# Gated masked cross-attention block followed by an int8-quantised gated feed-forward

A Trainium2 kernel in raw Bass, and a series of changes to it. Each change is traced through the code, then its result is given.

Each of the five engines runs its own program in one `nc.Block()`, and the only order between engines is the semaphores that the code raises and waits for by hand. For eight batches, PE makes scores, products with V and output projections in PSUM, Act takes the exponentials, DVE takes maxima and adds the gated residual into `x_rows`, Pool normalises the rows of the first seven into `v_all`, and SP moves data. The feed-forward part then runs in four rounds of 512 rows and six chunks of hidden features. DVE and Pool share the products of gate and up, and a global maximum sets the scale before the down projection. Buffers of different phases share the bytes of `arena`, and `Chain` counts one engine's own increments so that it can wait for its earlier results.

## The inputs

The reference program's inputs, by name, type and shape:

~~~text
x: float32 [8, 256, 256]
ctx_1024: float32 [8, 256, 256]
mask_BxS2_bf1: bool [8, 256]
mask_BxSxS2_bf1: bool [8, 256, 256]
g_xattn: float32 [1]
g_ffn: float32 [1]
L0_xattn_Wq: float32 [256, 256]
L0_xattn_Wk: float32 [256, 256]
L0_xattn_Wv: float32 [256, 256]
L0_xattn_Wo: float32 [256, 256]
L0_xattn_bo: float32 [256]
L0_ffn_clip_x: float32 [1]
L0_ffn_clip_down: float32 [1]
L0_ffn_w_gate: float32 [704, 256]
L0_ffn_w_up: float32 [704, 256]
L0_ffn_w_down: float32 [256, 704]
~~~

## The kernel

This version passes the check below. Parts that the changes do not touch are left out, as marked.

~~~python
from contextlib import ExitStack
import concourse.bass as bass
from concourse import mybir
P = 128
ALU = mybir.AluOpType
ACT = mybir.ActivationFunctionType
AX = mybir.AxisListType
F32 = mybir.dt.float32
BF16 = mybir.dt.bfloat16
U8 = mybir.dt.uint8
MAGIC = 12582912.0
QMAX = 127.0
MASKED = 1e30
EPS = 1e-5
class Chain:
    def __init__(self, engine, sem):
        self.engine, self.sem, self.base, self.n = engine, sem, 0, 0
    def then(self, instruction):
        instruction.then_inc(self.sem, 1)
        self.n += 1
        return self.base + self.n
    def wait(self):
        self.engine.wait_ge(self.sem, self.base + self.n)
    def step(self, instruction):
        self.then(instruction)
        self.wait()
    def loop(self, i, per_iteration):
        self.before = self.base + self.n
        self.per = per_iteration
        self.base, self.n = self.before + i * per_iteration, 0
    def end(self, iterations):
        assert self.n == self.per, (self.n, self.per)
        self.base, self.n = self.before + iterations * self.per, 0
def flamingo_block(nc, x, ctx_in, mask_rows, mask_full, g_xattn, g_ffn, Wq, Wk, Wv, Wo, bo,
                   clip_x, clip_down, w_gate, w_up, w_down, out):
    B, S, E = x.shape
    I = w_gate.shape[0]
    H = 16
    D = E // H
    EC = E // P
    QC = S // P
    NT = B * QC
    T = B * S
    IC = -(-I // P)
    ILAST = I - (IC - 1) * P
    GROUPS = H // 4
    TERM_GROUPS = ((0, 3, 0), (3, 2, 1), (5, 1, 2))
    HI, MID, LO = (0, 2), (1, 1), (2, 0)
    KR = 6 * D
    KM = KR + 2
    HH = H // 2
    NCH = 4
    CW = T // NCH
    CT = CW // P
    PE_AT = {("pv", 3): H + 1, "max_tr": 1, ("back", 3): H + 3, ("pv", 0): 5, "att_tr": H + 5, "out": H + 7,
             ("pv", 1): 9, "next_max_tr": 9, ("back", 0): 11, ("pv", 2): 13, ("back", 1): 13, ("back", 2): H}
    DVE_AT = {("rec", 0): 12, ("div", 0): 13, ("rec", 1): 14, ("div", 1): 14, ("rec", 2): H, ("div", 2): H + 1,
              ("div", 3): H + 5, ("rec", 3): H + 4, "residual": H + 8, ("stats", 0): H + 10, ("stats", 1): H + 11,
              "means": H + 12}
    ACT_AT = {("ot", 3): H + 1, "max": 1, ("ot", 0): 7, "att": H + 5, ("ot", 1): 11, "next_max": 9, ("ot", 2): 13}
    POOL_CHUNKS, DVE_CHUNKS = (1, 4), (0, 2, 3, 5)
    SCALE = float(D) ** -0.5
    assert E == 2 * P and S == 2 * P and D == 16 and CW == 512
    scratch = nc.dram_tensor("qk_parts", (B, 2, 3, E, S), BF16).ap()
# ... lines 65 to 67 left out
    with ExitStack() as stack:
        def sb(name, shape, dt=F32):
            return stack.enter_context(nc.sbuf_tensor(name, shape, dt))
        def pb(name, shape, dt=F32):
            return stack.enter_context(nc.psum_tensor(name, shape, dt))
        def sem(name):
            return stack.enter_context(nc.semaphore(name))
# ... lines 75 to 128 left out
        used = [0]
        def part(size, first=False):
            used[0] = size if first else used[0] + size
            assert used[0] <= 8192
            return arena[:, used[0] - size:used[0]]
# ... lines 134 to 136 left out
        ctx_t = part(2 * EC * S).rearrange("p (a n) -> p a n", a=2)
        parts = part(2 * 2 * 3 * EC * S // 2).bitcast(BF16).rearrange("p (a w k n) -> p a w k n", a=2, w=2, k=3)
        resid = sb("resid", [P, 2, 2, EC * S])
        o_t = part(2 * S, True).rearrange("p (a s) -> p a s", a=2)
        att = part(2 * QC * E).rearrange("p (a c e) -> p a c e", a=2, c=QC)
        att_t = part(EC * S).rearrange("p (c s) -> p c s", c=EC)
        xq = part(2 * CT * E, True).rearrange("p (a t e) -> p a t e", a=2, t=CT)
        xq_b = part(CT * E // 2).bitcast(BF16).rearrange("p (t e) -> p t e", t=CT)
        xq_t = part(EC * T // 2).bitcast(BF16).rearrange("p (c t) -> p c t", c=EC)
        silu = part(3 * CW).rearrange("p (a t) -> p a t", a=3)
        up_scaled = part(CW)
        h_round = wgu_rows[:].rearrange("p g c e -> p (g c e)").rearrange(
            "p (a c t) -> p a c t", a=CT, c=IC)
# ... lines 150 to 191 left out
        poison_sum, x_over_scale, last_hat = sem("poison_sum"), sem("x_over_scale"), sem("last_hat")
        xq_ready, xq_tr, xq_t_ready = sem("xq_ready"), sem("xq_tr"), sem("xq_t_ready")
        pool_h_done, up_copied, pool_x = sem("pool_h_done"), sem("up_copied"), sem("pool_x")
        gate_done, up_done, silu_done, h_done = sem("gate_done"), sem("up_done"), sem("silu_done"), sem("h_done")
        pad_zero, h_scale_ready = sem("pad_zero"), sem("h_scale_ready")
        y_rounded, y_free, hq_ready = sem("y_rounded"), sem("y_free"), sem("hq_ready")
        down_done, y_scaled, x2_stored = sem("down_done"), sem("y_scaled"), sem("x2_stored")
        out_last, summed = sem("out_last"), sem("summed")
        dve_chain, pool_chain = sem("dve_chain"), sem("pool_chain")
        G, CLIP, TG, EXPC, SIG = (scal[:, n:n + 2] for n in (0, 2, 4, 6, 8))
        AMAX, S_X, INV_X, HMAX, S_H, INV_H, OUT_S, PSUM_, PALL, TMP, TMP2 = (scal[:, n:n + 1] for n in range(10, 21))
        block = stack.enter_context(nc.Block())
        def tiles(b):
            return slice(QC * b, QC * b + QC) if isinstance(b, int) else bass.ds(b * QC, QC)
        def tile(t):
            return slice(t, t + 1) if isinstance(t, int) else bass.ds(t, 1)
        def at_head(places, h, b, p, first=False, ahead=True):
            return [(what, b - 1, 1 - p) if at >= H else (what, b, p) for what, at in places.items()
                    if at == h + H and not first or at == h and (ahead or "next" not in what)]
        def leftover(places):
            return [what for what, at in sorted(places.items(), key=lambda x: x[1]) if at >= H]
        def w_load(queue, n, w):
            queue.dma_start(w_rows[:, n], w.rearrange("(c p) e -> p c e", p=P)).then_inc(w_in[n], 16)
        def ctx_load(queue, b):
            if b >= 2:
                queue.wait_ge(ct_done, b - 1)
            queue.dma_start(ctx_rows[:, b % 2], ctx_dram[:, tiles(b)]).then_inc(c_in[b % 2], 16)
        def product_free(n, c):
            if c in POOL_CHUNKS:
                return pool_h_done, 2 * n + (c // 3 + 1)
            return h_done, 4 * n + (DVE_CHUNKS.index(c) + 1)
        def hats(n):
            return v_all[:, n * CT:(n + 1) * CT].rearrange("p t e -> p (t e)")
        def alone(engine):
            engine.sem_inc(carrier, 1)
        def pairs(engine, first, last, step):
            with engine.Fori(0, (last - first + 1) // 2) as i:
                step(i * 2 + first, first % 2, i)
                step(i * 2 + (first + 1), 1 - first % 2, i)
        @block.sync
        def _(sp):
            def x_load(b):
                if b >= 2:
                    sp.wait_ge(x_in[b % 2], 16 * (b // 2))
                sp.dma_start(x_rows[:, tiles(b)], x_dram[:, tiles(b)]).then_inc(x_in[b % 2], 16)
            for p in range(2):
                sp.sem_inc(parts_out[p], 16)
# ... lines 239 to 251 left out
            for g, w in enumerate((w_gate, w_up)):
                sp.dma_start(wgu_rows[:, g, 0:IC - 1],
                              w[0:(IC - 1) * P].rearrange("(c p) e -> p c e", p=P)).then_inc(ffn_w_in, 16)
                sp.dma_start(wgu_rows[0:ILAST, g, IC - 1], w[(IC - 1) * P:I]).then_inc(ffn_w_in, 16)
            sp.dma_start(wd_rows[:], w_down.rearrange("(c p) i -> p c i", p=P)).then_inc(ffn_w_in, 16)
            for b in range(5, B):
# ... lines 258 to 267 left out
            def max_rows(b, p, half):
                sp.wait_ge(mp_done, 2 * b + half + 1)
                for k in range(2):
                    sp.dma_start(q_st[KR + k:KR + k + 1, p, HH * half:HH * half + HH],
                                 max_parts[:, half, k]).then_inc(max_in[half], 16)
# ... lines 273 to 286 left out
            for p in range(2):
                sp.wait_ge(parts_out[p], 16 + 16 * B // 2)
            def step(b, p, i=None, ahead=True, after=True):
                max_rows(b, p, 1)
                if after:
                    sp.wait_ge(s_done, H * b + HH)
                    stack_load(b + 2, p, 0)
                if ahead:
                    max_rows(b + 1, 1 - p, 0)
                if after:
                    sp.wait_ge(s_done, H * b + H)
                    stack_load(b + 2, p, 1)
            step(0, 0)
            step(1, 1)
            pairs(sp, 2, 5, step)
            step(6, 0, after=False)
            step(7, 1, ahead=False, after=False)
            sp.wait_ge(scale_ready, 1)
            for b in range(B - 1):
                sp.wait_ge(x2_done, b + 1)
                sp.dma_start(out_dram[:, tiles(b)], x_rows[:, tiles(b)]).then_inc(x2_stored, 16)
            sp.wait_ge(out_last, 1)
            sp.dma_start(out_dram[:, tiles(B - 1)], x_rows[:, tiles(B - 1)]).then_inc(stored, 16)
            sp.wait_ge(stored, 16)
            sp.wait_ge(summed, 16 * (B - 1))
        @block.gpsimd
        def _(pool):
            chain = Chain(pool, pool_chain)
            pool.memset(ident_f[:], 0.0).then_inc(idents, 1)
            pool.memset(ident_b[:], 0.0).then_inc(idents, 1)
            pool.wait_ge(idents, 2)
# ... lines 318 to 321 left out
            pool.sem_inc(rs2_ready, 1)
            pool.memset(wd_t[ILAST:P, IC - 1], 0.0).then_inc(pad_zero, 1)
            pool.wait_ge(pad_zero, 1)
            def rstd(y, var, v, t, out):
# ... lines 326 to 333 left out
                return pool.tensor_tensor(out, y, t, ALU.mult)
            def project_rstd(b, p, i=None):
                pool.wait_ge(stats_done, b + 1)
                rstd(rs1[:, p], mv1[:, p, :, 1], newton[:, 0], newton[:, 1], rs1[:, p]).then_inc(rstd_done, 1)
            def lo_parts(b, p):
                for w in range(2):
                    pool.wait_ge(mid_done, 2 * b + w + 1)
                    pool.tensor_tensor(parts[:, p, w, LO[w]], resid[:, p, w], parts[:, p, w, MID[w]],
                                       ALU.subtract).then_inc(lo_done, 1)
            def project(b, p, i=None):
                project_rstd(b + 3, 1 - p)
                lo_parts(b, p)
# ... lines 346 to 356 left out
            def v_copy(b, p):
                alone(pool)
                pool.tensor_copy(v_cur[:, p, :, :, 0:D],
                                 v_all[:, tiles(b)].rearrange("p c (h d) -> p c h d", h=H)).then_inc(v_ready, 1)
            def max_split(b, half):
                pool.wait_ge(mf_done, 2 * b + half + 1)
# ... lines 363 to 366 left out
            def second_rstd(b):
                pool.wait_ge(means_done, b + 1)
                alone(pool)
                rstd(newton[:, 2], mv2_now[:, :, 1], newton[:, 0], newton[:, 1], rs2[:, tiles(b)]).then_inc(rs2_ready, 1)
            def hat(b):
                pool.wait_ge(v_ready, b + 1)
                pool.wait_ge(rs2_ready, b + 2)
                for c in range(QC):
                    t = tile(b * QC + c)
                    done = pool.tensor_scalar(v_all[:, t].squeeze(1), x_rows[:, t].squeeze(1), mv2_now[:, c, 0:1],
                                              rs2[:, t], ALU.subtract, ALU.mult)
                done.then_inc(hat_done, 1)
            def step(b, p, i=None, first=False, early=False, ahead=True):
                if not first:
                    pool.wait_ge(max_in[1], 32 * b)
                max_split(b, 1)
                pool.tensor_tensor(x_rows[:, tiles(b)], x_rows[:, tiles(b)],
                                   tg_bo[:].unsqueeze(1).to_broadcast([P, QC, E]), ALU.add
                                   ).then_inc(x_res_ready, 1)
                if ahead:
                    if not first:
                        pool.wait_ge(pv_done, GROUPS * b)
                    v_copy(b + 1, 1 - p)
                if not early:
                    hat(b - 2)
                if ahead:
                    pool.wait_ge(max_in[0], 32 * (b + 1))
                    max_split(b + 1, 0)
                if not first:
                    second_rstd(b - 1)
# ... lines 397 to 401 left out
            pool.wait_ge(v_stored, B + 1)
            pool.wait_ge(consts, 1)
            v_copy(0, 0)
            pool.wait_ge(tg_ready, 1)
            step(0, 0, first=True, early=True)
            step(1, 1, early=True)
            for b in range(2, B - 1):
                step(b, b % 2)
            step(7, 1, ahead=False)
            hat(B - 2)
            second_rstd(B - 1)
            pool.wait_ge(rs2_ready, B + 1)
            pool.wait_ge(pv_done, GROUPS * B)
            pool.memset(h_all[ILAST:P, IC - 1], 0.0).then_inc(pad_zero, 1)
            pool.wait_ge(pad_zero, 2)
            def over_scale(n):
                pool.tensor_scalar(xq[:, n % 2].rearrange("p t e -> p (t e)"), hats(n), INV_X, MAGIC, ALU.mult, ALU.add
                                   ).then_inc(pool_x, 1)
            pool.wait_ge(scale_ready, 1)
            pool.wait_ge(last_hat, 1)
            pool.wait_ge(xq_ready, 1)
            over_scale(2)
            for n in range(NCH):
                for m, c in enumerate(POOL_CHUNKS):
                    pool.wait_ge(silu_done, n * IC + c + 4)
                    pool.wait_ge(up_copied, 2 * n + m + 1)
                    pool.tensor_tensor(h_all[:, c, n * CW:(n + 1) * CW], up_scaled[:], silu[:, 1], ALU.mult
                                       ).then_inc(pool_h_done, 1)
                    if n == 0 and m == 0:
                        pool.wait_ge(xq_ready, 2)
                        over_scale(3)
            pool.wait_ge(x2_stored, 16 * (B - 1))
            for b in range(B - 1):
                pool.wait_ge(y_scaled, b + 5)
                pool.dma_start(out_dram[:, tiles(b)], v_all[:, tiles(b)], accum_op=ALU.add).then_inc(summed, 16)
        @block.scalar
        def _(act):
            ctx_load(act, 0)
            w_load(act, 1, Wk)
            w_load(act, 2, Wv)
            act.dma_start(mask_u8[:], mask_full.rearrange("b (c p) s -> p (b c) s", p=P)).then_inc(mask_in, 16)
# ... lines 443 to 453 left out
            def xt_copy(b, p):
                act.wait_ge(xt_done, b + 1)
                act.activation(xn_t[:, p], bank_b[:, p], ACT.Copy).then_inc(xn_t_ready, 1)
            def project(b, p, j, ahead=True, pieces=(0, 0, 0)):
                for w, done in enumerate((q_done, k_done)):
                    act.wait_ge(done, b + 1)
                    if w == 0:
                        act.wait_ge(parts_out[p], 16 * j + 16)
                    act.activation(parts[:, p, w, HI[w]], bank_a[:, w], ACT.Copy).then_inc(hi_done, 1)
                    if w == 0:
                        round_weights(pieces[0], pieces[1])
                for w in range(2):
                    act.wait_ge(res_done, 2 * b + w + 3)
                    act.activation(parts[:, p, w, MID[w]], resid[:, p, w], ACT.Copy).then_inc(mid_done, 1)
                    if w == 0:
                        act.wait_ge(v_done, b + 1)
# ... lines 470 to 480 left out
            def max_copy(b, half, start=False):
                act.wait_ge(mt_done, 2 * b + half + 1)
                if not start:
                    act.wait_ge(mp_done, 2 * b + half - 1)
                act.activation(max_f[:, half], bank_m[0:HH, 0:S], ACT.Copy).then_inc(mf_done, 1)
            weight_pieces = [(wgu_rows[0:r, g, c], g * IC + c, r) for g in range(2) for c in range(IC)
                             for r in [P if c < IC - 1 else ILAST]]
# ... lines 488 to 499 left out
            def project_and_mask(b, p, j):
                project(b, p, j)
                mask_biases(b)
            pairs(act, 0, 3, project_and_mask)
            act.wait_ge(small_in, 80)
            act.activation(TG, G, ACT.Tanh).then_inc(tanhs, 1)
            act.activation(EXPC, CLIP, ACT.Exp, scale=-1.0).then_inc(tanhs, 1)
            weight_copy(3)
            project(4, 0, 2)
# ... lines 509 to 513 left out
            def exp(b, h, start):
                act.wait_ge(s_done, H * b + h + 1)
                if not (start and h < HH):
                    act.wait_ge(pv_done, GROUPS * b + h // 4 - 1)
                act.activation(p_buf[:, h % HH], bank_a[:, h % 2].rearrange("p (c s) -> p c s", c=QC), ACT.Exp,
                               scale=SCALE).then_inc(exp_done, 1)
            def ot_copy(b, g, start=False):
                act.wait_ge(pv_done, GROUPS * b + g + 1)
                if not start:
                    act.wait_ge(ot_tr, GROUPS * b + g - 1)
                act.activation(o_t[:, g % 2], bank_o[:, 0:S], ACT.Copy).then_inc(ot_done, 1)
            def att_copy(b):
                act.wait_ge(at_tr, b + 1)
                act.activation(att_t[:], bank_m[:].rearrange("p (c s) -> p c s", c=EC), ACT.Copy
                               ).then_inc(at_done, 1)
            def ffn_weights(n):
                act.wait_ge(wq_tr, n + 1)
                bank = bank_b[:, n % 2].bitcast(BF16)
                if n < 6:
                    g, c = n // 3, 2 * (n % 3)
                    w = min(2 * P, I - c * P)
                    act.activation(wgu_t[:, g, :, c * P:c * P + w],
                                   bank[:, 0:2 * EC * P].rearrange("p (k f) -> p k f", k=EC)[:, :, 0:w],
                                   ACT.Copy).then_inc(wq_ready, 1)
                elif n < 9:
                    c = 2 * (n - 6)
                    w = 2 if n < 8 else 1
                    act.activation(wd_t[:, c:c + w], bank[:, 0:w * E].rearrange("p (c e) -> p c e", c=w),
                                   ACT.Copy).then_inc(wq_ready, 1)
                else:
                    act.activation(wd_t[0:ILAST, IC - 1], bank[0:ILAST, 0:E], ACT.Copy).then_inc(wq_ready, 1)
            def other(what, b, start=False):
                if what == "max":
                    max_copy(b, 1, start)
                elif what == "next_max":
                    max_copy(b + 1, 0)
                elif what == "att":
                    att_copy(b)
                else:
                    ot_copy(b, what[1], start and what[1] < 2)
            def step(b, p, i=None, first=False, ahead=True):
                for h in range(H):
                    exp(b, h, first)
                    for what, of, _ in at_head(ACT_AT, h, b, p, first, ahead):
                        other(what, of, first)
                    if not ahead and h >= HH:
                        ffn_weights(h - HH)
# ... lines 561 to 564 left out
                other(what, 7)
                if what == ("ot", 3):
                    ffn_weights(8)
                    ffn_weights(9)
            act.activation(scal[:, 21:22], magic[:], ACT.Silu)
            act.wait_ge(rs2_ready, B + 1)
            act.wait_ge(row_done, B)
            for c in range(QC):
                t = (B - 1) * QC + c
                done = act.activation(v_all[:, t], v_all[:, t], ACT.Copy, scale=rs2[:, t:t + 1])
            done.then_inc(last_hat, 1)
            act.wait_ge(scale_ready, 1)
            def xq_copy(n):
                act.wait_ge(xq_tr, n + 1)
                act.activation(xq_t[:, :, bass.ds(n * CW, CW)],
                               bank_m[:].bitcast(BF16).rearrange("p (k t) -> p k t", k=EC), ACT.Copy
                               ).then_inc(xq_t_ready, 1)
            def silus(n, copy=True):
                for c in range(IC):
# ... lines 584 to 587 left out
                    act.activation(silu[0:r, c % 3], bank_b[0:r, c % 3], ACT.Silu,
                                   scale=w_scale_x[0:r, c:c + 1]).then_inc(silu_done, 1)
                    if c in POOL_CHUNKS:
                        act.wait_ge(up_done, u + 1)
# ... lines 592 to 602 left out
            with act.Fori(0, NCH) as n:
                for q in range(CT):
                    t = n * CT + q
                    act.wait_ge(y_free, t + 1)
                    act.activation(h_round[:, q], h_all[:, :, bass.ds(t * P, P)], ACT.Identity,
                                   scale=INV_H, bias=magic[:]).then_inc(y_rounded, 1)
        @block.vector
        def _(dve):
# ... lines 611 to 633 left out
            def ctx_copy(b, p):
                dve.wait_ge(ct_done, b + 1)
                dve.tensor_copy(ctx_t[:, p], bank_b[:, 2 + p]).then_inc(ctx_t_ready, 1)
            def maxima(b, p, h, bank):
                dve.wait_ge(a_done, H * b + h + 1)
                dve.tensor_reduce(neg_max[:, p, :, h], bank.rearrange("p (c s) -> p c s", c=QC),
                                  axis=AX.X, op=ALU.max, negate=True).then_inc(max_done, 1)
            def project(b, p, j, xs=True, st=True, heads=None):
                if xs:
# ... lines 643 to 657 left out
            def mask_sums(n):
                dve.wait_ge(mask_in, 16)
                t = bass.ds(n * (NT // 4), NT // 4)
                chain.then(dve.tensor_reduce(mask_sum[:, t], mask_u8[:, t], axis=AX.X, op=ALU.add))
# ... lines 662 to 687 left out
            chain.wait()
            dve.tensor_reduce(mask_all[:], mask_sum[:], axis=AX.X, op=ALU.min).then_inc(all_ready, 1)
            project(4, 0, 2, heads=range(0, 4))
            chain.step(dve.tensor_reduce(w_amax[:, 2 * IC:], wd_rows[:], axis=AX.X, op=ALU.max, apply_absolute_value=True))
# ... lines 692 to 694 left out
            dve.wait_ge(tanhs, 2)
            dve.tensor_scalar(tg_bo[:], tg_bo[:], TG[:, 0:1], None, ALU.mult).then_inc(tg_ready, 1)
            chain.step(dve.tensor_scalar(EXPC, EXPC, 1.0, None, ALU.add))
            chain.then(dve.reciprocal(SIG, EXPC))
# ... lines 699 to 701 left out
            chain.step(dve.tensor_scalar(poison[:], poison[:], 0.0, None, ALU.mult))
            dve.tensor_reduce(PSUM_, poison[:], axis=AX.X, op=ALU.add).then_inc(poison_sum, 1)
            dve.tensor_scalar(gate_x[:], poison[:], TG[:, 0:1], None, ALU.add).then_inc(gate_ready, 1)
            dve.tensor_copy(full_rows[:], bank_o[:, NT:NT + 1]).then_inc(full_ready, 1)
            project(6, 0, 3, xs=False, st=False, heads=range(8, 12))
            project(7, 1, 3, xs=False, st=False, heads=range(12, 16))
            rows = bank_m[:, 0:QC * P].rearrange("p (c h x) -> p c h x", c=QC, h=4)
            def reciprocals(b, g):
                dve.wait_ge(ot_tr, GROUPS * b + g + 1)
                chain.then(dve.reciprocal(rec[:, g % 2], rows[:, :, :, D]))
            def divide(b, p, g):
                chain.wait()
                dve.tensor_tensor(att[:, p, :, 4 * D * g:4 * D * (g + 1)].rearrange("p c (h d) -> p c h d", h=4),
                                  rows[:, :, :, 0:D],
                                  rec[:, g % 2].unsqueeze(3).to_broadcast([P, QC, 4, D]), ALU.mult
                                  ).then_inc(nrm_done, 1)
            def residual(b):
                dve.wait_ge(x_res_ready, b + 1)
                dve.wait_ge(wo_done, b + 1)
                for c in range(QC):
                    t = tile(b * QC + c)
                    done = dve.scalar_tensor_tensor(x_rows[:, t].squeeze(1), bank_m[:, c * E:(c + 1) * E],
                                                    gate_x[:, t], x_rows[:, t].squeeze(1), ALU.mult, ALU.add)
                done.then_inc(x2_done, 1)
            def row_stats(b, c):
                dve.wait_ge(x2_done, b + 1)
                alone(dve)
                chain.then(dve.bn_stats(stats2[:, c], x_rows[:, tile(b * QC + c)]))
            def row_means(b):
# ... lines 731 to 740 left out
                done.then_inc(means_done, 1)
            def row_maxima(b):
                dve.wait_ge(hat_done, b + 1)
                dve.tensor_reduce(row_max[:, tiles(b)], v_all[:, tiles(b)], axis=AX.X, op=ALU.max,
                                  apply_absolute_value=True).then_inc(row_done, 1)
            def last_row_maxima():
                dve.wait_ge(means_done, B)
                dve.wait_ge(v_ready, B)
                for c in range(QC):
                    chain.then(dve.tensor_scalar(v_all[:, (B - 1) * QC + c], x_rows[:, (B - 1) * QC + c], mv2_now[:, c, 0:1], None,
                                                 ALU.subtract))
                chain.wait()
                dve.tensor_reduce(row_max[:, tiles(B - 1)], v_all[:, tiles(B - 1)], axis=AX.X, op=ALU.max, apply_absolute_value=True
                                  ).then_inc(row_done, 1)
            def whole_weights(u):
                ranges = ((wgu_b[:, :, 0:IC - 1], wgu_rows[:, :, 0:IC - 1]),
                          (wgu_b[0:ILAST, :, IC - 1], wgu_rows[0:ILAST, :, IC - 1]), (wd_b[:], wd_rows[:]))
                if u == 0:
                    dve.wait_ge(w_rounded, 2 * IC + EC)
                    for whole, rounded in ranges:
                        chain.then(dve.tensor_scalar(whole, rounded, -MAGIC, None, ALU.add))
                if u == 2:
                    chain.wait()
                    for whole, _ in ranges:
                        done = dve.tensor_scalar(whole, whole, QMAX, -QMAX - 1, ALU.min, ALU.max)
                    done.then_inc(w_whole, 1)
                if u == 3:
                    for c in range(EC):
                        done = dve.tensor_scalar(wd_diag[:, c], ident_f[:], w_scale[:, 2 * IC + c:2 * IC + c + 1],
                                                 None, ALU.mult)
                    done.then_inc(diag_ready, 1)
            def other(what, b, p):
                if what == "residual":
                    residual(b)
                elif what == "means":
                    row_means(b)
                elif what[0] == "stats":
                    row_stats(b, what[1])
                elif what[0] == "rec":
                    reciprocals(b, what[1])
                else:
                    divide(b, p, what[1])
            def step(b, p, first=False, early=False, ahead=True):
                for h in range(H):
                    for what, of, q in at_head(DVE_AT, h, b, p, first):
                        other(what, of, q)
                    if h == H - 2 and not early:
                        row_maxima(b - 2)
                    if ahead:
                        maxima(b + 1, 1 - p, h, bank_b[:, h % 4])
                    elif h % 2:
                        whole_weights(h // 2)
            step(0, 0, first=True, early=True)
            step(1, 1, early=True)
            with dve.Fori(0, 2) as i:
                chain.loop(i, 12)
                step(i * 2 + 2, 0)
                step(i * 2 + 3, 1)
            chain.end(2)
            step(6, 0)
            step(7, 1, ahead=False)
            for what in leftover(DVE_AT):
                if what == "residual":
                    row_maxima(B - 2)
                other(what, 7, 1)
            last_row_maxima()
            dve.wait_ge(diag_done, 1)
            chain.step(dve.tensor_reduce(PALL, bank_o[:, E:E + P], axis=AX.X, op=ALU.add))
            chain.then(dve.tensor_tensor(SIG[:, 0:1], SIG[:, 0:1], PALL, ALU.add))
            dve.tensor_copy(wd_scale[:], bank_o[:, 0:E]).then_inc(wd_scale_ready, 1)
            dve.wait_ge(rs2_ready, B + 1)
            dve.wait_ge(row_done, B)
            last = slice((B - 1) * QC, B * QC)
            chain.step(dve.tensor_tensor(row_max[:, last], row_max[:, last], rs2[:, last], ALU.mult))
            dve.tensor_reduce(TMP, row_max[:], axis=AX.X, op=ALU.max).then_inc(amax_part, 1)
            dve.wait_ge(amax_spread, 1)
            chain.step(dve.tensor_reduce(AMAX, bank_m[:, 0:P], axis=AX.X, op=ALU.max))
            chain.step(dve.tensor_scalar(S_X, AMAX, SIG[:, 0:1], 1.0 / QMAX, ALU.mult, ALU.mult))
            dve.reciprocal(INV_X, S_X).then_inc(scale_ready, 1)
            dve.wait_ge(scale_ready, 1)
            def quantise(n, a):
                dve.wait_ge(xq_tr, n)
                if n == 1:
                    dve.wait_ge(x_over_scale, 1)
                else:
                    dve.wait_ge(pool_x, n - 1)
                chain.then(dve.tensor_scalar(xq_b[:], xq[:, tile(a)].squeeze(1), -MAGIC, QMAX, ALU.add, ALU.min))
            def clip():
                chain.wait()
                dve.tensor_scalar(xq_b[:], xq_b[:], -QMAX - 1, None, ALU.max).then_inc(xq_ready, 1)
            chain.step(dve.tensor_scalar(xq[:, 0].rearrange("p t e -> p (t e)"), hats(0), INV_X, MAGIC, ALU.mult, ALU.add))
            chain.then(dve.tensor_scalar(xq_b[:], xq[:, 0], -MAGIC, QMAX, ALU.add, ALU.min))
            chain.then(dve.tensor_scalar(w_scale_x[:], w_scale[:, 0:2 * IC], S_X, None, ALU.mult))
            clip()
            quantise(1, 1)
            clip()
            up_banks = (bank_b[:, 3], bank_a[:, 0], bank_a[:, 1])
            dve.wait_ge(pad_zero, 2)
            MAX_PAIRS = ((0, 2), (1, 3), (4, 5))
            def h_maxima(n, pair):
                c, d = MAX_PAIRS[pair]
                for m in (c, d):
                    if m in POOL_CHUNKS:
                        dve.wait_ge(pool_h_done, 2 * n + m // 3 + 2)
                    else:
                        dve.wait_ge(h_done, 4 * n + DVE_CHUNKS.index(m) + 3)
                chain.then(dve.tensor_reduce(h_max[:, bass.ds(n * IC + 2 * pair, 2)],
                                             h_all[:, c:d + 1:d - c, bass.ds(n * CW, CW)], axis=AX.X, op=ALU.max,
                                             apply_absolute_value=True))
            def products(n, ahead=False):
                for c, pair in zip(DVE_CHUNKS, (None, 2, 0, 1)):
                    r, u = (P if c < IC - 1 else ILAST), n * IC + c
                    dve.wait_ge(up_done, u + 1)
                    dve.wait_ge(silu_done, u + 4)
                    dve.scalar_tensor_tensor(h_all[0:r, c, bass.ds(n * CW, CW)], up_banks[c % 3][0:r],
                                             w_scale_x[0:r, IC + c:IC + c + 1], silu[0:r, c % 3],
                                             ALU.mult, ALU.mult).then_inc(h_done, 1)
                    if pair == 2 and n:
                        h_maxima(n - 1, 2)
                    elif pair in (0, 1):
                        h_maxima(n, pair)
                    if ahead and c == 3:
                        quantise(n + 2, n)
                    if ahead and c == IC - 1:
                        clip()
            for n in range(NCH):
                products(n, ahead=n < 2)
            h_maxima(NCH - 1, 2)
            chain.wait()
            dve.tensor_reduce(TMP2, h_max[:], axis=AX.X, op=ALU.max).then_inc(amax_part, 1)
            dve.wait_ge(amax_spread, 2)
            chain.step(dve.tensor_reduce(HMAX, bank_m[:, 0:P], axis=AX.X, op=ALU.max))
            chain.step(dve.tensor_scalar(S_H, HMAX, SIG[:, 1:2], 1.0 / QMAX, ALU.mult, ALU.mult))
            dve.reciprocal(INV_H, S_H).then_inc(h_scale_ready, 1)
# ... lines 875 to 877 left out
                def round_tile(i):
                    dve.wait_ge(y_rounded, i + 1)
                    dve.tensor_scalar(hq[:, :, i * P:(i + 1) * P], h_round[:, i % CT], -MAGIC, None, ALU.add
                                      ).then_inc(y_free, 1)
# ... lines 882 to 894 left out
            def scale_down(b):
                if b == 0:
                    chain.wait()
                dve.wait_ge(down_done, b + 1)
                dve.tensor_tensor(v_all[:, tiles(b)], bank_b[:, b % 4].rearrange("p (c e) -> p c e", c=QC),
                                  wd_scale[:].unsqueeze(1).to_broadcast([P, QC, E]), ALU.mult
                                  ).then_inc(y_scaled, 1)
            for b in range(B):
                whole(b)
# ... lines 904 to 906 left out
            scale_down(B - 1)
            dve.wait_ge(y_scaled, B + 4)
            dve.tensor_tensor(x_rows[:, tiles(B - 1)], x_rows[:, tiles(B - 1)], v_all[:, tiles(B - 1)], ALU.add
                              ).then_inc(out_last, 1)
        @block.tensor
        def _(pe):
# ... lines 913 to 1005 left out
            def ffn_weights(n):
                if n == 0:
                    pe.wait_ge(w_whole, 1)
                    pe.wait_ge(max_done, B * H)
                bank = bank_b[:, n % 2].bitcast(BF16)
                if n >= 2:
                    pe.wait_ge(wq_ready, n - 1)
                if n < 6:
                    g = n // 3
                    for k in range(EC):
                        for a in range(2):
                            c = 2 * (n % 3) + a
                            r = P if c < IC - 1 else ILAST
                            done = tr(bank[:, (2 * k + a) * P:(2 * k + a) * P + r],
                                      wgu_b[0:r, g, c, k * P:(k + 1) * P], ident_b[0:r, 0:r])
                else:
                    cs = ((0, 1), (2, 3), (4,), (5,))[n - 6]
                    for a, c in enumerate(cs):
                        r = P if c < IC - 1 else ILAST
                        for f in range(EC):
                            done = tr(bank[0:r, a * E + f * P:a * E + (f + 1) * P],
                                      wd_b[:, f, c * P:c * P + r], ident_b[:])
                done.then_inc(wq_tr, 1)
# ... lines 1029 to 1090 left out
                def other(what, b, p, used, start=False):
                    if what == "max_tr":
                        return max_tr(b, p, 1, used)
                    if what == "next_max_tr":
                        return max_tr(b + 1, 1 - p, 0, used)
                    if what == "att_tr":
                        return att_tr(b, p, used)
                    if what == "out":
                        return project_out(b, used)
                    if what[0] == "back":
                        return back_tr(b, what[1], used)
                    product_with_v(b, p, what[1], start and what[1] == 0)
                    return used
                def step(b, p, j, used, first=False, ahead=True):
                    for h in range(H):
                        scores_for_exp(b, p, h, first)
                        if ahead:
                            scores_for_max(b + 1, 1 - p, j + p, h)
                        for what, of, q in at_head(PE_AT, h, b, p, first, ahead):
                            used = other(what, of, q, used, first)
                        if not ahead and h >= H // 2:
                            ffn_weights(h - H // 2)
                    return used
                def last_used(b):
                    at, what = max((at, what) for what, at in PE_AT.items() if what[0] == "back" and at < H)
                    return nrm_done, GROUPS * (b - 1) + what[1] + 1
# ... lines 1117 to 1131 left out
            full = pe.value_load(full_rows[0:1, 0:1], min_val=0, max_val=P * S)
            with pe.If(full == P * S):
                used = attend(False)
            with pe.Else():
                attend(True)
            pe.wait_ge(*used)
            def spread(to, column):
                return tr(to, column.to_broadcast([P, P]), ident_f[:])
            pe.wait_ge(diag_ready, 1)
            pe.wait_ge(poison_sum, 1)
            mm(bank_o[:, 0:E], ones_f[:], wd_diag[:].rearrange("p c e -> p (c e)"), start=True, stop=True)
            spread(bank_o[:, E:E + P], PSUM_).then_inc(diag_done, 1)
            pe.wait_ge(wq_ready, 10)
            pe.wait_ge(amax_part, 1)
            spread(bank_m[:, 0:P], TMP).then_inc(amax_spread, 1)
            pe.wait_ge(wd_scale_ready, 1)
            def xq_transpose(n):
                pe.wait_ge(xq_ready, n + 1)
                bank = bank_m[:].bitcast(BF16)
                for k in range(EC):
                    for t in range(CT):
                        done = tr(bank[:, k * CW + t * P:k * CW + (t + 1) * P], xq_b[:, t, k * P:(k + 1) * P],
                                  ident_b[:])
                done.then_inc(xq_tr, 1)
            xq_transpose(0)
            up_banks = (bank_b[:, 3], bank_a[:, 0], bank_a[:, 1])
            def gate_up(n, ahead=True):
                pe.wait_ge(xq_t_ready, n + 1)
                for c in range(IC):
                    r, u = (P if c < IC - 1 else ILAST), n * IC + c
                    for g, (to, free, done) in enumerate((
                            (bank_b[0:r, c % 3], (silu_done, u + 1), gate_done),
                            (up_banks[c % 3][0:r], product_free(n, c), up_done))):
                        pe.wait_ge(*free)
                        alone(pe)
                        for k in range(EC):
                            last = mm(to, wgu_t[:, g, k, c * P:c * P + r], xq_t[:, k, bass.ds(n * CW, CW)],
                                      start=(k == 0), stop=(k == EC - 1))
                        last.then_inc(done, 1)
                    if ahead and c == 2:
                        xq_transpose(n + 1)
            with pe.Fori(0, NCH - 1) as n:
                gate_up(n)
            gate_up(NCH - 1, ahead=False)
            pe.wait_ge(amax_part, 2)
            spread(bank_m[:, 0:P], TMP2).then_inc(amax_spread, 1)
            def down(n, p, i=None):
                for q in range(2):
                    b = n * 2 + q
                    pe.wait_ge(y_scaled, b + 1)
                    for c in range(QC):
                        pe.wait_ge(hq_ready, b * QC + c + 1)
                        for f in range(IC):
                            last = mm(bank_b[:, 2 * p + q, c * E:(c + 1) * E],
                                      hq[:, f, bass.ds(b * S + c * P, P)], wd_t[:, f],
                                      start=(f == 0), stop=(f == IC - 1))
                    last.then_inc(down_done, 1)
            pe.wait_ge(pad_zero, 2)
            pairs(pe, 0, 3, down)
_INS = ['x', 'ctx_1024', 'mask_BxS2_bf1', 'mask_BxSxS2_bf1', 'g_xattn', 'g_ffn', 'L0_xattn_Wq', 'L0_xattn_Wk',
        'L0_xattn_Wv', 'L0_xattn_Wo', 'L0_xattn_bo', 'L0_ffn_clip_x', 'L0_ffn_clip_down', 'L0_ffn_w_gate',
        'L0_ffn_w_up', 'L0_ffn_w_down']
def kernel(**inputs):
# ... lines 1195 to 1200 left out
    for name in _INS:
# ... lines 1202 to 1205 left out
        args.append(nc.dram_tensor(f"in_{name}", a.shape, _mybir.dt.from_np(a.dtype), kind="ExternalInput").ap())
    shape = inputs['x'].shape
    out = nc.dram_tensor("out_0", shape, _mybir.dt.float32, kind="ExternalOutput").ap()
# ... lines 1209 to 1212 left out
~~~

## The check

Each version is built for the chip and then run in the instruction-level simulator with its race detector on. The run must end, and the outputs must be finite and agree with the reference within bounds. A version can fail by a data race (a PSUM bank conflict among them), a semaphore race, a deadlock, NaN or inf, wrong values, a read of memory that it has not written, or a refusal by the build. The simulator fills memory that was never written with NaN and refuses most reads of bytes that still belong to an earlier tile.

## Change 1, to the kernel above

This one passes the check and is taken as given; some later changes start from it.

~~~diff
--- before.py
+++ after.py
@@ -195,8 +195,8 @@
         gate_done, up_done, silu_done, h_done = sem("gate_done"), sem("up_done"), sem("silu_done"), sem("h_done")
         pad_zero, h_scale_ready = sem("pad_zero"), sem("h_scale_ready")
         y_rounded, y_free, hq_ready = sem("y_rounded"), sem("y_free"), sem("hq_ready")
-        down_done, y_scaled, x2_stored = sem("down_done"), sem("y_scaled"), sem("x2_stored")
-        out_last, summed = sem("out_last"), sem("summed")
+        down_done, y_scaled, out_ready = sem("down_done"), sem("y_scaled"), sem("out_ready")
+        out_last = sem("out_last")
         dve_chain, pool_chain = sem("dve_chain"), sem("pool_chain")
         G, CLIP, TG, EXPC, SIG = (scal[:, n:n + 2] for n in (0, 2, 4, 6, 8))
         AMAX, S_X, INV_X, HMAX, S_H, INV_H, OUT_S, PSUM_, PALL, TMP, TMP2 = (scal[:, n:n + 1] for n in range(10, 21))
@@ -301,14 +301,12 @@
             pairs(sp, 2, 5, step)
             step(6, 0, after=False)
             step(7, 1, ahead=False, after=False)
-            sp.wait_ge(scale_ready, 1)
-            for b in range(B - 1):
-                sp.wait_ge(x2_done, b + 1)
-                sp.dma_start(out_dram[:, tiles(b)], x_rows[:, tiles(b)]).then_inc(x2_stored, 16)
+            with sp.Fori(0, B - 1) as b:
+                sp.wait_ge(out_ready, b + 1)
+                sp.dma_start(out_dram[:, tiles(b)], x_rows[:, tiles(b)]).then_inc(stored, 16)
             sp.wait_ge(out_last, 1)
             sp.dma_start(out_dram[:, tiles(B - 1)], x_rows[:, tiles(B - 1)]).then_inc(stored, 16)
-            sp.wait_ge(stored, 16)
-            sp.wait_ge(summed, 16 * (B - 1))
+            sp.wait_ge(stored, 16 * B)
         @block.gpsimd
         def _(pool):
             chain = Chain(pool, pool_chain)
@@ -430,10 +428,10 @@
                     if n == 0 and m == 0:
                         pool.wait_ge(xq_ready, 2)
                         over_scale(3)
-            pool.wait_ge(x2_stored, 16 * (B - 1))
-            for b in range(B - 1):
+            with pool.Fori(0, B - 1) as b:
                 pool.wait_ge(y_scaled, b + 5)
-                pool.dma_start(out_dram[:, tiles(b)], v_all[:, tiles(b)], accum_op=ALU.add).then_inc(summed, 16)
+                pool.tensor_tensor(x_rows[:, tiles(b)], x_rows[:, tiles(b)], v_all[:, tiles(b)], ALU.add
+                                   ).then_inc(out_ready, 1)
         @block.scalar
         def _(act):
             ctx_load(act, 0)
@@ -820,7 +818,7 @@
             dve.wait_ge(scale_ready, 1)
             def quantise(n, a):
                 dve.wait_ge(xq_tr, n)
-                if n == 1:
+                if isinstance(n, int):
                     dve.wait_ge(x_over_scale, 1)
                 else:
                     dve.wait_ge(pool_x, n - 1)
@@ -836,36 +834,36 @@
             clip()
             up_banks = (bank_b[:, 3], bank_a[:, 0], bank_a[:, 1])
             dve.wait_ge(pad_zero, 2)
-            MAX_PAIRS = ((0, 2), (1, 3), (4, 5))
-            def h_maxima(n, pair):
-                c, d = MAX_PAIRS[pair]
-                for m in (c, d):
-                    if m in POOL_CHUNKS:
-                        dve.wait_ge(pool_h_done, 2 * n + m // 3 + 2)
-                    else:
-                        dve.wait_ge(h_done, 4 * n + DVE_CHUNKS.index(m) + 3)
-                chain.then(dve.tensor_reduce(h_max[:, bass.ds(n * IC + 2 * pair, 2)],
-                                             h_all[:, c:d + 1:d - c, bass.ds(n * CW, CW)], axis=AX.X, op=ALU.max,
+            def h_maximum(n, c):
+                r, u = (P if c < IC - 1 else ILAST), n * IC + c
+                if c in POOL_CHUNKS:
+                    dve.wait_ge(pool_h_done, 2 * n + c // 3 + 2)
+                else:
+                    dve.wait_ge(h_done, 4 * n + DVE_CHUNKS.index(c) + 3)
+                chain.then(dve.tensor_reduce(h_max[0:r, tile(u)], h_all[0:r, c, bass.ds(n * CW, CW)], axis=AX.X, op=ALU.max,
                                              apply_absolute_value=True))
             def products(n, ahead=False):
-                for c, pair in zip(DVE_CHUNKS, (None, 2, 0, 1)):
+                for c, maxima_of in zip(DVE_CHUNKS, ((), (0,), (2, 1), (3,))):
                     r, u = (P if c < IC - 1 else ILAST), n * IC + c
                     dve.wait_ge(up_done, u + 1)
                     dve.wait_ge(silu_done, u + 4)
                     dve.scalar_tensor_tensor(h_all[0:r, c, bass.ds(n * CW, CW)], up_banks[c % 3][0:r],
                                              w_scale_x[0:r, IC + c:IC + c + 1], silu[0:r, c % 3],
                                              ALU.mult, ALU.mult).then_inc(h_done, 1)
-                    if pair == 2 and n:
-                        h_maxima(n - 1, 2)
-                    elif pair in (0, 1):
-                        h_maxima(n, pair)
+                    for m in maxima_of:
+                        h_maximum(n, m)
                     if ahead and c == 3:
                         quantise(n + 2, n)
                     if ahead and c == IC - 1:
                         clip()
-            for n in range(NCH):
-                products(n, ahead=n < 2)
-            h_maxima(NCH - 1, 2)
+                h_maximum(n, IC - 1)
+                h_maximum(n, 4)
+            with dve.Fori(0, 2) as n:
+                chain.loop(n, IC + 1)
+                products(n, ahead=True)
+            chain.end(2)
+            products(2)
+            products(3)
             chain.wait()
             dve.tensor_reduce(TMP2, h_max[:], axis=AX.X, op=ALU.max).then_inc(amax_part, 1)
             dve.wait_ge(amax_spread, 2)
~~~

## Change 2, on top of change 1

~~~diff
--- before.py
+++ after.py
@@ -195,8 +195,8 @@
         gate_done, up_done, silu_done, h_done = sem("gate_done"), sem("up_done"), sem("silu_done"), sem("h_done")
         pad_zero, h_scale_ready = sem("pad_zero"), sem("h_scale_ready")
         y_rounded, y_free, hq_ready = sem("y_rounded"), sem("y_free"), sem("hq_ready")
-        down_done, y_scaled, out_ready = sem("down_done"), sem("y_scaled"), sem("out_ready")
-        out_last = sem("out_last")
+        down_done, y_scaled, x2_stored = sem("down_done"), sem("y_scaled"), sem("x2_stored")
+        out_last, summed = sem("out_last"), sem("summed")
         dve_chain, pool_chain = sem("dve_chain"), sem("pool_chain")
         G, CLIP, TG, EXPC, SIG = (scal[:, n:n + 2] for n in (0, 2, 4, 6, 8))
         AMAX, S_X, INV_X, HMAX, S_H, INV_H, OUT_S, PSUM_, PALL, TMP, TMP2 = (scal[:, n:n + 1] for n in range(10, 21))
@@ -301,12 +301,14 @@
             pairs(sp, 2, 5, step)
             step(6, 0, after=False)
             step(7, 1, ahead=False, after=False)
-            with sp.Fori(0, B - 1) as b:
-                sp.wait_ge(out_ready, b + 1)
-                sp.dma_start(out_dram[:, tiles(b)], x_rows[:, tiles(b)]).then_inc(stored, 16)
+            sp.wait_ge(scale_ready, 1)
+            for b in range(B - 1):
+                sp.wait_ge(x2_done, b + 1)
+                sp.dma_start(out_dram[:, tiles(b)], x_rows[:, tiles(b)]).then_inc(x2_stored, 16)
             sp.wait_ge(out_last, 1)
             sp.dma_start(out_dram[:, tiles(B - 1)], x_rows[:, tiles(B - 1)]).then_inc(stored, 16)
-            sp.wait_ge(stored, 16 * B)
+            sp.wait_ge(stored, 16)
+            sp.wait_ge(summed, 16 * (B - 1))
         @block.gpsimd
         def _(pool):
             chain = Chain(pool, pool_chain)
@@ -428,10 +430,10 @@
                     if n == 0 and m == 0:
                         pool.wait_ge(xq_ready, 2)
                         over_scale(3)
-            with pool.Fori(0, B - 1) as b:
+            pool.wait_ge(x2_stored, 16 * (B - 1))
+            for b in range(B - 1):
                 pool.wait_ge(y_scaled, b + 5)
-                pool.tensor_tensor(x_rows[:, tiles(b)], x_rows[:, tiles(b)], v_all[:, tiles(b)], ALU.add
-                                   ).then_inc(out_ready, 1)
+                pool.dma_start(out_dram[:, tiles(b)], v_all[:, tiles(b)], accum_op=ALU.add).then_inc(summed, 16)
         @block.scalar
         def _(act):
             ctx_load(act, 0)
@@ -1133,16 +1135,21 @@
             with pe.Else():
                 attend(True)
             pe.wait_ge(*used)
+            def keep_busy(n, bank):
+                for _ in range(n):
+                    mm(bank, ident_f[:], x_rows[:, 0:2].rearrange("p t e -> p (t e)"), start=True, stop=True)
             def spread(to, column):
                 return tr(to, column.to_broadcast([P, P]), ident_f[:])
             pe.wait_ge(diag_ready, 1)
             pe.wait_ge(poison_sum, 1)
             mm(bank_o[:, 0:E], ones_f[:], wd_diag[:].rearrange("p c e -> p (c e)"), start=True, stop=True)
             spread(bank_o[:, E:E + P], PSUM_).then_inc(diag_done, 1)
+            keep_busy(5, bank_b[:, 3])
             pe.wait_ge(wq_ready, 10)
             pe.wait_ge(amax_part, 1)
             spread(bank_m[:, 0:P], TMP).then_inc(amax_spread, 1)
             pe.wait_ge(wd_scale_ready, 1)
+            keep_busy(5, bank_b[:, 3])
             def xq_transpose(n):
                 pe.wait_ge(xq_ready, n + 1)
                 bank = bank_m[:].bitcast(BF16)
@@ -1152,6 +1159,7 @@
                                   ident_b[:])
                 done.then_inc(xq_tr, 1)
             xq_transpose(0)
+            keep_busy(2, bank_b[:, 3])
             up_banks = (bank_b[:, 3], bank_a[:, 0], bank_a[:, 1])
             def gate_up(n, ahead=True):
                 pe.wait_ge(xq_t_ready, n + 1)
@@ -1171,8 +1179,10 @@
             with pe.Fori(0, NCH - 1) as n:
                 gate_up(n)
             gate_up(NCH - 1, ahead=False)
+            keep_busy(7, bank_m[:])
             pe.wait_ge(amax_part, 2)
             spread(bank_m[:, 0:P], TMP2).then_inc(amax_spread, 1)
+            keep_busy(6, bank_b[:, 3])
             def down(n, p, i=None):
                 for q in range(2):
                     b = n * 2 + q
~~~

The change restores the plain store followed by an accumulating DMA, and adds `keep_busy` matmuls on `x_rows[:, 0:2]` to PE. Two things are to be checked: whether `x_rows[:, 0:2]` is written and stable whenever `keep_busy` reads it, and whether `bank_b[:, 3]` and `bank_m` hold no result still to be read when `keep_busy` writes them.

`tiles(0)` is 0:2, so the operand is batch 0. Its writers are the load, Pool's addition of `tg_bo` and DVE's `residual(0)`, which raises `x2_done` to 1; DVE waits for that count in `row_stats(0, c)`. `diag_ready` comes from `whole_weights(3)` in DVE's step 7, far behind, and PE waits for it before the first `keep_busy`. Pool's later addition into `x_rows` is gone: its DMAs read `v_all`, after `x2_stored` 112. No later write to `x_rows` touches tiles 0 and 1, so the operand is stable.

`bank_b[:, 3]` was last read by `maxima` for batch 7 in DVE's step 6, also ahead of `diag_ready`. The first three calls precede `gate_up`, which opens with `start=(k == 0)`. Before `keep_busy(7, bank_m[:])`, `gate_up(3)` has waited for `xq_t_ready` 4, so Act has copied `xq_transpose(3)`. The last call follows `amax_part` 2, raised by DVE after round 3's products have read `bank_b[:, 3]`. The Trainium skill (TensorE: Matmul & The Clock Gate) has MATMULs complete in program order, so `spread` and `down` land after the filler.

Verdict: it passes the check.

Result: the version passed the check.

## Change 3, on top of change 1

~~~diff
--- before.py
+++ after.py
@@ -821,7 +821,7 @@
                 if isinstance(n, int):
                     dve.wait_ge(x_over_scale, 1)
                 else:
-                    dve.wait_ge(pool_x, n - 1)
+                    dve.wait_ge(pool_x, n * 2 - 2)
                 chain.then(dve.tensor_scalar(xq_b[:], xq[:, tile(a)].squeeze(1), -MAGIC, QMAX, ALU.add, ALU.min))
             def clip():
                 chain.wait()
~~~

The change raises the count of `pool_x` that `quantise` waits for inside the loop from `n - 1` to `n * 2 - 2`. Two things are to be checked: whether `over_scale(3)` can run without anything that DVE does after its first wait on `pool_x`, and whether Pool's increments of `pool_x` reach the awaited count in both iterations.

Before the loop DVE has run `clip()` twice, so `xq_ready` is 2. `over_scale(3)` needs that count and Pool's product of chunk 1 in round 0, which waits for `silu_done` 5 and `up_copied` 1. PE's matmuls for chunks 0 and 1 ask for `h_done` 1, below the 3 that DVE's first product brings, and for `pool_h_done` 1. None of this needs DVE past `quantise(2, 0)`, whose count is 2 * 2 - 2 = 2, so round 0 goes through.

In round 1 the argument is 3 and the count is 4. `pool_x` is raised only in `over_scale`, which Pool calls twice, so it ends at 2. DVE stops after its product of chunk 3, with `h_done` at 4 + 2 + 3 = 9. PE in `gate_up(2)` needs 10 at chunk 2, the product of chunk 5 that DVE never issues. Chunk 4 of round 2 then gets no gate, so `silu_done` stays below the 20 that Pool awaits. SP waits for `out_ready` 1, which lies behind that on Pool. Nothing left on Pool raises `pool_x`, so every engine stays parked.

Verdict: it deadlocks.

Result: the version deadlocked.

~~~text
DeadlockException: Deadlock detected!
simulate(): machine quiescent with 6 timeline(s) still parked — deadlock:
  The program has branches, so an instruction said to be still to come may never run.
  Core 0: DVE is stuck at I-6021 (FusedRegOps, just before kernel.py:825): pool_x (Sem190) is 2 and must be >= 4. Everything found on this core that adds to it has run; PL I-850 (TensorScalarPtr, kernel.py:416) is the last in program order.
  Core 0: PL is stuck at I-864 (EventSemaphore, just before kernel.py:426): silu_done (Sem193) is 17 and must be >= 20. ACT I-1515 (Activation, kernel.py:586) adds 1 on each pass of its loop, and ACT is stuck in that loop at I-1533; 11 more instructions would add to it.
[cut]
~~~

## Change 4, on top of change 1

~~~diff
--- before.py
+++ after.py
@@ -140,6 +140,7 @@
         o_t = part(2 * S, True).rearrange("p (a s) -> p a s", a=2)
         att = part(2 * QC * E).rearrange("p (a c e) -> p a c e", a=2, c=QC)
         att_t = part(EC * S).rearrange("p (c s) -> p c s", c=EC)
+        centred = part(QC * E).rearrange("p (c e) -> p c e", c=QC)
         xq = part(2 * CT * E, True).rearrange("p (a t e) -> p a t e", a=2, t=CT)
         xq_b = part(CT * E // 2).bitcast(BF16).rearrange("p (t e) -> p t e", t=CT)
         xq_t = part(EC * T // 2).bitcast(BF16).rearrange("p (c t) -> p c t", c=EC)
@@ -569,7 +570,7 @@
             act.wait_ge(row_done, B)
             for c in range(QC):
                 t = (B - 1) * QC + c
-                done = act.activation(v_all[:, t], v_all[:, t], ACT.Copy, scale=rs2[:, t:t + 1])
+                done = act.activation(v_all[:, t], centred[:, c], ACT.Copy, scale=rs2[:, t:t + 1])
             done.then_inc(last_hat, 1)
             act.wait_ge(scale_ready, 1)
             def xq_copy(n):
@@ -743,12 +744,11 @@
                                   apply_absolute_value=True).then_inc(row_done, 1)
             def last_row_maxima():
                 dve.wait_ge(means_done, B)
-                dve.wait_ge(v_ready, B)
                 for c in range(QC):
-                    chain.then(dve.tensor_scalar(v_all[:, (B - 1) * QC + c], x_rows[:, (B - 1) * QC + c], mv2_now[:, c, 0:1], None,
+                    chain.then(dve.tensor_scalar(centred[:, c], x_rows[:, (B - 1) * QC + c], mv2_now[:, c, 0:1], None,
                                                  ALU.subtract))
                 chain.wait()
-                dve.tensor_reduce(row_max[:, tiles(B - 1)], v_all[:, tiles(B - 1)], axis=AX.X, op=ALU.max, apply_absolute_value=True
+                dve.tensor_reduce(row_max[:, tiles(B - 1)], centred[:], axis=AX.X, op=ALU.max, apply_absolute_value=True
                                   ).then_inc(row_done, 1)
             def whole_weights(u):
                 ranges = ((wgu_b[:, :, 0:IC - 1], wgu_rows[:, :, 0:IC - 1]),
@@ -821,7 +821,7 @@
                 if isinstance(n, int):
                     dve.wait_ge(x_over_scale, 1)
                 else:
-                    dve.wait_ge(pool_x, n - 1)
+                    dve.wait_ge(pool_x, n * 2 - 2)
                 chain.then(dve.tensor_scalar(xq_b[:], xq[:, tile(a)].squeeze(1), -MAGIC, QMAX, ALU.add, ALU.min))
             def clip():
                 chain.wait()
~~~

The change puts the last batch's centred rows in a new arena buffer, `centred`, instead of `v_all`, and makes `quantise` wait for `pool_x` at `n * 2 - 2`. Two things are to be checked: whether the bytes of `centred` stay unwritten by other arena buffers until Act has read them, and whether `pool_x` reaches the awaited count in every iteration.

The arena offsets follow from `part`. The attention group starts at 0: `o_t` takes 512 columns, `att` 1024, `att_t` 512, so `centred` is 2048 to 2560. The next group restarts at 0: `xq` takes 2048, so `xq_b` is 2048 to 2560 as well, the same bytes.

Act reads `centred` after `row_done` 8 and signals the end with `last_hat`. Only Pool waits for `last_hat`. DVE goes on from `last_row_maxima` through `diag_done`, `rs2_ready`, `row_done`, `amax_spread` and `scale_ready`; on Act's side the `amax_spread` path reaches only `at_done` 8, raised by `att_copy(7)`, ahead of these reads. DVE then writes `xq_b` from `xq[:, 0]` with nothing placing that write after Act's reads of `centred`. That is a data race on `arena`.

For `pool_x`, `quantise` receives 2 and 3 in the loop and waits for 2 and 4, while `over_scale` is called twice and brings the count to 2. The second iteration could never pass. DVE's first write of `xq_b` stands before that loop, so the race is met first.

Verdict: it fails with a data race.

Result: the version failed with a data race.

~~~text
RaceCondition: Single-core race (core 0)
WRITE(arena) without proper synchronization with prior op READ(arena) which is Activation instruction #274, but this WRITE is only synchronized with Activation instructions through #272.
Prior Instruction I-1494 : ACT Activation wait:S[row_done]>=8 out=[dt.float32@v_all_set+3584:[[4096, 128], [1, 256]]] in=[dt.float32@arena_set+2048:[[8192, 128], [1, 256]], 0, dt.float32@rs2_set+14:[[16, 128], [1, 1]], 0] func=ActivationFunctionType.Copy 
[cut]
~~~

## Change 5, to the kernel above

~~~diff
--- before.py
+++ after.py
@@ -820,7 +820,7 @@
             dve.wait_ge(scale_ready, 1)
             def quantise(n, a):
                 dve.wait_ge(xq_tr, n)
-                if n == 1:
+                if isinstance(n, int):
                     dve.wait_ge(x_over_scale, 1)
                 else:
                     dve.wait_ge(pool_x, n - 1)
@@ -848,24 +848,26 @@
                                              h_all[:, c:d + 1:d - c, bass.ds(n * CW, CW)], axis=AX.X, op=ALU.max,
                                              apply_absolute_value=True))
             def products(n, ahead=False):
-                for c, pair in zip(DVE_CHUNKS, (None, 2, 0, 1)):
+                for c, pair in zip(DVE_CHUNKS, (None, None, 0, 1)):
                     r, u = (P if c < IC - 1 else ILAST), n * IC + c
                     dve.wait_ge(up_done, u + 1)
                     dve.wait_ge(silu_done, u + 4)
                     dve.scalar_tensor_tensor(h_all[0:r, c, bass.ds(n * CW, CW)], up_banks[c % 3][0:r],
                                              w_scale_x[0:r, IC + c:IC + c + 1], silu[0:r, c % 3],
                                              ALU.mult, ALU.mult).then_inc(h_done, 1)
-                    if pair == 2 and n:
-                        h_maxima(n - 1, 2)
-                    elif pair in (0, 1):
+                    if pair is not None:
                         h_maxima(n, pair)
                     if ahead and c == 3:
                         quantise(n + 2, n)
                     if ahead and c == IC - 1:
                         clip()
-            for n in range(NCH):
-                products(n, ahead=n < 2)
-            h_maxima(NCH - 1, 2)
+                h_maxima(n, 2)
+            with dve.Fori(0, 2) as n:
+                chain.loop(n, IC // 2 + 1)
+                products(n, ahead=True)
+            chain.end(2)
+            products(2)
+            products(3)
             chain.wait()
             dve.tensor_reduce(TMP2, h_max[:], axis=AX.X, op=ALU.max).then_inc(amax_part, 1)
             dve.wait_ge(amax_spread, 2)
~~~

The change rolls the first two rounds of `products` into a `Fori`, moves `h_maxima(n, 2)` to the end of its own round, and lets `quantise` branch on the type of `n`. Two things are to be checked: whether each iteration adds exactly `IC // 2 + 1` to `dve_chain`, and whether each `quantise` call waits for the write of the `xq` half it reads.

In an iteration `chain.then` is reached by `h_maxima(n, 0)` at chunk 3, `h_maxima(n, 1)` at chunk 5, `h_maxima(n, 2)` at the end and `quantise` once. The products raise `h_done` and `clip` raises `xq_ready`, so the sum is 4 = `IC // 2 + 1`. The moved `h_maxima(n, 2)` waits for `pool_h_done` 2n + 3, Pool's chunk 4 of the same round. DVE has by then seen `up_done` 6n + 6, so PE has made that chunk's up values, and `clip` has already released the next transpose. Rounds 2 and 3 run the same three pairs, so all 24 columns of `h_max` are written, over all rows.

`quantise(1, 1)` passes an integer and waits for `x_over_scale`. In the `Fori`, `n + 2` is not an integer, so the wait is `pool_x` at n + 1. Count 1 is `over_scale(2)`, which writes `xq[:, 0]`, and round 0 reads half 0; count 2 is `over_scale(3)`, which writes half 1, read in round 1. `over_scale(3)` needs `xq_ready` 2, raised before the loop, and Pool's first product, so both counts arrive.

Verdict: it passes the check.

Result: the version passed the check.
